# A change to a kernel

A Trainium2 kernel in Tile for eight cores. Each change is traced through the code before it is run; then its result is given, and at the end why.

## The inputs

From the reference program:

~~~python
kernel_name = 'mk_cond_resid_d1_seqx_r4_ac04f9'
~~~

The reference program's inputs, by name, type and shape, before any split over the cores:

~~~text
x: bfloat16 [32, 64, 1024]
cond_512: bfloat16 [32, 128]
L0_cond_weights: bfloat16 [4, 64, 64, 3]
L0_cond_biases: bfloat16 [4, 64]
L0_cond_mod_w: bfloat16 [4, 64, 128]
L0_cond_mod_b: bfloat16 [4, 64]
~~~

## The kernel

This version passes the check below.

~~~python
from contextlib import ExitStack
import concourse.bass as bass
from concourse import mybir
from concourse.libnrt import (
    PhysicalAddress,
    get_dma_mask_from_physical,
    logical_to_physical_core_id,
)
F32 = mybir.dt.float32
BF16 = mybir.dt.bfloat16
ACT = mybir.ActivationFunctionType
OP = mybir.AluOpType
E = mybir.EngineType
L = 1024
PAD = 3
EPS = 1e-8 * 64 * 9
CK = [1.0, 6.0, 15.0, 20.0, 15.0, 6.0, 1.0]
CHUNKS = [(256, 256), (512, 256), (768, 256), (0, 256)]
PIECES = [(252, 516), (516, 772), (772, 1024), (0, 252)]
STORES = [(0, 2, 2, 2), (0, 6, 2, 2), (0, 3, 2, 7), (0, 5, 4, 2), (0, 12, 4, 1)]
STORES += [(1, 2, 4, 1), (1, 6, 6, 1), (1, 12, 4, 1)]
STORES += [(2, 2, 4, 1), (2, 6, 6, 1), (2, 12, 4, 1), (3, 2, 10, 1), (3, 12, 4, 1)]
US = lambda s: range(s[1], s[1] + s[2] * s[3], s[3])
def input_shard_spec():
    ax = ("core_a", "core_b", "hbm")
    return {"x": (ax, None, None), "cond_512": (ax, None)}
def kernel(tc, ins, outs):
    nc = tc.nc
    x, style = ins["x"], ins["cond_512"]
    w, bias = ins["L0_cond_weights"], ins["L0_cond_biases"]
    mw, mb = ins["L0_cond_mod_w"], ins["L0_cond_mod_b"]
    out = outs[0]
    pe, dve, act, pool = nc.tensor, nc.vector, nc.scalar, nc.gpsimd
    H = (slice(0, 64), slice(64, 128))
    with tc.sbuf_pool(name="sb", bufs=1) as sb, tc.psum_pool(name="ps", bufs=1) as ps:
        n_bank, sent = [0], [0]
        def bank(shape, tag):
            n_bank[0] += 1
            return ps.tile(shape, F32, name=f"bk{n_bank[0]}", tag=tag, bufs=1)
        T = lambda shape, dt, name: sb.tile(shape, dt, name=name)
        zero = T([128, 128], BF16, "zero")
        STY = T([128, 128], BF16, "STY")
        MB = T([128, 64], BF16, "MB")
        BI = T([64, 64], BF16, "BI")
        warm = T([128, 1], F32, "warm")
        eps = T([128, 1], F32, "eps")
        mw_sb = T([128, 2, 128], BF16, "mw_sb")
        w_sb = T([128, 4, 192], BF16, "w_sb")
        X = T([128, 2, L], BF16, "X")
        ident = T([128, 128], BF16, "ident")
        I2 = T([128, 64], BF16, "I2")
        CI = T([128, 7, 64], BF16, "CI")
        Y = T([128, 2, L + 2 * PAD], BF16, "Y")
        Ye = T([128, 2, 16], BF16, "Ye")
        Z = T([128, 2, 20], F32, "Z")
        Y2 = T([128, 2, 16], BF16, "Y2")
        Y3 = T([128, 2, 16], F32, "Y3")
        Rcv = [T([128, 7, 2, wd], BF16, f"rcv{j}") for j, (_, wd) in enumerate(CHUNKS)]
        O = [T([128, 2, wd], BF16, f"O{j}") for j, (_, wd) in enumerate(CHUNKS)]
        styT = T([128, 2, 2, 2], BF16, "styT")
        sty8 = styT[:].rearrange("p h a t -> p (h a t)")
        mwT = T([128, 4, 64], BF16, "mwT")
        WT = T([128, 4, 3, 64], BF16, "WT")
        SQ = T([64, 4, 3, 64], BF16, "SQ")
        s2q = T([64, 4, 8], BF16, "s2q")
        s16 = T([128, 4, 4], F32, "s16")
        s_all = T([64, 4, 8], F32, "s_all")
        sq = T([128, 4, 8], F32, "sq")
        dp = T([128, 4, 8], F32, "dp")
        DPOS = {2: 0, 0: 1, 1: 2, 3: 3}
        d16 = lambda l: dp[:, DPOS[l]]
        mbT = T([128, 4], F32, "mbT")
        W1s = T([128, 2, 3, 64], BF16, "W1s")
        WS = T([128, 3, 64], BF16, "WS")
        B0 = T([128, 2, 3, 64], BF16, "B0")
        V = T([128, 2, 5, 64], BF16, "V")
        W2c = T([128, 9, 64], BF16, "W2c")
        G = T([128, 2, 7, 64], BF16, "G")
        e23 = T([128, 2], F32, "e23")
        dd = T([128, 2], F32, "dd")
        db = T([128, 2], F32, "db")
        eb0 = T([128, 2, 2], F32, "eb0")
        es = T([128, 2, 2], F32, "es")
        eb = T([128, 2, 2], F32, "eb")
        sv = T([64, 8], BF16, "sv")
        v3 = T([128, 2], F32, "v3")
        v3b = T([128, 2], BF16, "v3b")
        W3f = T([128, 64], F32, "W3f")
        W3s = T([128, 64], BF16, "W3s")
        XB = T([128, 2, L], F32, "XB")
        XE = T([128, 2, 2, 2], F32, "XE")
        XBe = T([128, 2, 2, 5], BF16, "XBe")
        wv = w[:, :, :, :].rearrange("l o c k -> o l (c k)")
        xv = x[:, :, :].rearrange("(t h) c l -> t (h c) l", h=2)
        wk = lambda rows, l, k: w_sb[rows, l - rows.start // 64].rearrange("p (c k) -> p k c", k=3)[:, k]
        with ExitStack() as stack:
            stack.enter_context(tc.manual_schedule(engines={E.PE, E.DVE, E.Activation, E.Pool, E.SP}))
            S = bank([128, 512], "S")
            E1 = bank([128, 512], "E1")
            pdvw = S[:, 0:256].rearrange("p (l n) -> p l n", l=4)
            pdv = pdvw[:, :, 0:8]
            p_b = S[:, 256:258]
            psvw = E1[:, 0:256].rearrange("p (l n) -> p l n", l=4)
            psv = psvw[:, :, 0:8]
            p_st = E1[:, 256:264].rearrange("p (a h t) -> p a h t", a=2, h=2)
            ec = [b[:, 272:284] for b in (S, E1)]
            ez = [b[:, 300:340].rearrange("p (t s n) -> p t s n", t=2, s=2) for b in (S, E1)]
            e3 = [b[:, 340:364].rearrange("p (t s n) -> p t s n", t=2, s=2) for b in (S, E1)]
            e4 = [b[:, 364:368].rearrange("p (s n) -> p s n", s=2) for b in (S, E1)]
            def smm(dst, lhsT, rhs, start=False, stop=True):
                pe.matmul(dst, lhsT, rhs, start=start, stop=stop, skip_group_check=True)
            def mm2(dst, lhsT, rhs, **kw):
                for c in range(2):
                    pe.matmul(dst[H[c]], lhsT, rhs, **kw)
            def fill(dst, *cols):
                for n in cols:
                    pe.matmul(dst[:, 0:n], zero[:], zero[:, 0:1].to_broadcast([128, n]), start=True, stop=True)
            def fill4(p0, p1, n, rows=(0, 1)):
                for r in rows:
                    for c in range(2):
                        pe.matmul(
                            (p0, p1)[r][H[c], 0:n], zero[H[r], 0:64], zero[H[r], 0:1].to_broadcast([64, n]),
                            start=True, stop=True,
                        )
            dve.memset(STY[:], 0.0)
            dve.memset(zero[:], 0.0)
            dve.memset(MB[:], 0.0)
            dve.memset(eps[:], EPS)
            dve.memset(BI[:], 0.0)
            nc.sync.dma_start(
                out=mw_sb[:], in_=mw[:, :, :].rearrange("l c s -> (l c) s").rearrange("(p a) s -> p a s", a=2)
            )
            nc.scalar.dma_start(out=w_sb[0:64, 2:3], in_=wv[:, 2:3])
            nc.gpsimd.dma_start(out=STY[0:4], in_=style[:, :])
            nc.gpsimd.dma_start(out=MB[0:4], in_=mb[:, :])
            w01 = wv[:, 0:2]
            w01 = bass.AP(w01.tensor, w01.offset, [[64 * 192, 2]] + [list(d) for d in w01.ap])
            nc.sync.dma_start(out=w_sb[:, 0:2], in_=w01)
            nc.scalar.dma_start(out=w_sb[0:64, 3:4], in_=wv[:, 3:4])
            nc.sync.dma_start(out=BI[0:4], in_=bias[:, :])
            nc.sync.dma_start(out=X[:, 0], in_=xv[0])
            nc.sync.dma_start(out=X[:, 1], in_=xv[1])
            act.activation(warm[:], zero[:, 0:1], ACT.Sqrt)
            pool.memset(ident[:], 0.0)
            pool.affine_select(
                out=ident[:], in_=ident[:], compare_op=OP.not_equal, fill=1.0,
                base=0, pattern=[[-1, 128]], channel_multiplier=1,
            )
            cc = stack.enter_context(
                tc.collective(
                    replica_groups=[list(range(8))], shared_outs=[r[:] for r in Rcv], sems=len(STORES) + 1
                )
            )
            for ap in (Ye[:], Z[:], Y2[:], Y3[:], Y[:, :, 0:PAD], Y[:, :, L + PAD :]):
                pool.memset(ap, 0.0)
            dve.tensor_tensor(I2[:], ident[:, 0:64], ident[:, 64:128], op=OP.add)
            FB = bank([128, 512], "E0")
            fill(FB, *[256] * 8, 128)
            p_mw = [bank([128, 128], t) for t in ("b0", "b4")]
            for a in range(2):
                pe.matmul(p_mw[a][:], mw_sb[:, a], ident[:], start=True, stop=True)
            fill(FB, 192)
            pe.matmul(p_st[:, 0], STY[:], ident[:, 0:4], start=True, stop=True)
            pe.matmul(p_st[:, 1], STY[:], ident[:, 0:4].rearrange("p (t h) -> p h t", t=2), start=True, stop=True)
            fill(FB, 192)
            mwv = mwT[:].rearrange("p l c -> p (l c)").rearrange("p (q a) -> p a q", a=2)
            act.copy(mwv[:, 1], p_mw[1][:])
            dve.tensor_copy(mwv[:, 0], p_mw[0][:])
            dve.tensor_copy(styT[:].rearrange("p h a t -> p a h t"), p_st)
            for k in range(7):
                dve.tensor_scalar(CI[:, k], I2[:], CK[k] / 32.0, None, op0=OP.mult)
            p_w2, p_w3m = bank([128, 3, 64], "b1"), bank([128, 256], "b2")
            p_w3, p_mb = p_w3m[:, 0:192].rearrange("p (k o) -> p k o", k=3), p_w3m[:, 192:196]
            p_w01 = bank([128, 2, 3, 64], "b3")
            p_wt = {0: p_w01[:, 0], 1: p_w01[:, 1], 2: p_w2[:], 3: p_w3}
            FB2 = bank([128, 512], "b0")
            def w_transpose(l):
                for k in range(3):
                    mm2(p_wt[l][:, k], wk(H[0], l, k), ident[0:64, 0:64], start=True, stop=True)
                    fill4(None, FB2, 64, (1,))
            w_transpose(2)
            def copies(ap, n):
                return bass.AP(ap.tensor, ap.offset, [list(ap.ap[0]), [0, n], list(ap.ap[1])])
            for i, l in enumerate((2, 3, 1, 0)):
                smm(psvw[H[0], l].rearrange("p (b n) -> p b n", n=8), mwT[:, l], copies(sty8, 8), start=(i == 0), stop=False)
                smm(
                    psvw[H[1], l].rearrange("p (b n) -> p b n", n=4), mwT[:, l], copies(sty8[:, 4:8], 16),
                    start=(i == 0), stop=False,
                )
            for c in range(2):
                smm(psv[H[c]], MB[:], ident[:, 0:4].unsqueeze(2).to_broadcast([128, 4, 8]))
            w_transpose(3)
            act.activation(SQ[:, 2], p_wt[2][0:64], ACT.Square)
            act.activation(s2q[:], psv[0:64], ACT.Square)
            dve.tensor_copy(WT[:, 2], p_wt[2])
            dve.tensor_copy(WT[:, 3], p_wt[3])
            dve.tensor_copy(s16[:], psv[:, :, 0:4])
            dve.tensor_copy(s_all[:], psv[0:64])
            pool.tensor_tensor(SQ[:, 3], WT[0:64, 3], WT[0:64, 3], op=OP.mult)
            pool.tensor_tensor(e23[:], s16[:, 2, 2:4], s16[:, 1, 2:4], op=OP.mult)
            def demod(l):
                i = DPOS[l]
                for k in range(3):
                    for c, rhs, n in ((0, s2q[:, l], 8), (1, s2q[:, l, 4:8], 4)):
                        smm(
                            pdvw[H[c], i].rearrange("p (b n) -> p b n", n=n), SQ[:, l, k], copies(rhs, 64 // n),
                            start=(l == 2 and k == 0), stop=(k == 2),
                        )
            def root(i0, i1):
                act.activation(sq[:, i0:i1], pdv[:, i0:i1], ACT.Sqrt, bias=eps[:])
            def recip(i0, i1):
                dve.reciprocal(dp[:, i0:i1], sq[:, i0:i1])
            w_transpose(0)
            demod(2)
            w_transpose(1)
            for c in range(2):
                smm(p_mb[H[c]], BI[:], ident[0:64, 0:4], start=True)
            root(0, 1)
            act.activation(SQ[:, 0:2], p_w01[0:64], ACT.Square)
            dve.tensor_scalar(WS[:], WT[:, 3], s16[:, 3, 0:1], None, op0=OP.mult)
            recip(0, 1)
            dve.tensor_copy(mbT[:], p_mb)
            dve.tensor_scalar(B0[:, 0], WS[:], d16(2)[:, 0:1], None, op0=OP.mult)
            dve.tensor_scalar(B0[:, 1], WT[:, 3], s16[:, 3, 1:2], d16(2)[:, 1:2], op0=OP.mult, op1=OP.mult)
            for t in range(2):
                act.activation(W1s[:, t], p_wt[0], ACT.Copy, scale=s16[:, 0, 2 + t : 3 + t])
            pA = bank([128, 5, 64], "b4")
            pB = bank([128, 4, 64], "E0")
            for i, t in enumerate((2, 0, 1)):
                for up in (0, 1):
                    par = (up + t) % 2
                    Ks = list(range(par, 7, 2))
                    pos = (Ks[0] - t + 2 - up) // 2
                    for c in range(2):
                        pe.matmul(
                            (pA, pB)[up][H[c], pos : pos + len(Ks)], wk(H[up], 1, t), CI[H[up], par:7:2],
                            start=(i == 0), stop=(i == 2), skip_group_check=True,
                        )
            def edge_scales(i, l):
                pool.tensor_scalar(eb0[:, i], s16[:, l + 1, 0:2], (0.25, 0.125)[i], None, op0=OP.mult)
                pool.tensor_tensor(
                    es[:, i], eb0[:, i], s16[:, 1, 0:2] if i == 0 else d16(2)[:, 0:2], op=OP.mult
                )
                pool.tensor_scalar(eb[:, i], eb0[:, i], mbT[:, l : l + 1], None, op0=OP.mult)
            def xb(j, t, eng):
                a, b = CHUNKS[j][0], sum(CHUNKS[j])
                if eng is act:
                    act.activation(XB[:, t, a:b], X[:, t, a:b], ACT.Identity, bias=mbT[:, 3:4])
                else:
                    eng.tensor_scalar(XB[:, t, a:b], X[:, t, a:b], mbT[:, 3:4], None, op0=OP.add)
            demod(3)
            demod(0)
            demod(1)
            root(1, 4)
            dve.tensor_copy(W2c[:, 0:5], pA[:])
            act.copy(W2c[:, 5:9], pB[:])
            dve.reciprocal(dp[:, 1:3, 0:2], sq[:, 1:3, 0:2])
            pool.tensor_scalar(sv[:], s_all[:, 2], mbT[0:64, 1:2], None, op0=OP.mult)
            pool.tensor_tensor(W3f[:], WT[:, 3, 0], WT[:, 3, 1], op=OP.add)
            pool.tensor_tensor(W3s[:], W3f[:], WT[:, 3, 2], op=OP.add)
            xe_src = X[:].rearrange("p t (a b) -> p t a b", b=2)[:, :, 0:512:511]
            pool.tensor_scalar(XE[:], xe_src, mbT[:, 3:4], None, op0=OP.add)
            pool.tensor_tensor(dd[:], d16(0)[:, 0:2], d16(1)[:, 0:2], op=OP.mult)
            pool.tensor_scalar(db[:], d16(1)[:, 0:2], mbT[:, 0:1], None, op0=OP.mult)
            pV = [bank([128, 5, 64], t) for t in ("b0", "b2")]
            for t3 in range(3):
                for r in range(2):
                    for c in range(2):
                        pe.matmul(
                            pV[r][H[c], t3 : t3 + 3], wk(H[r], 2, t3), B0[H[r], c],
                            start=(t3 == 0), stop=(t3 == 2), skip_group_check=True,
                        )
            def conv1_taps(j, p, qs):
                c0, c1 = PIECES[j]
                for q in qs:
                    lo, hi = max(c0, -q), min(c1, L - q)
                    for r in range(2):
                        for c in range(2):
                            pe.matmul(
                                p[r][H[c], lo - c0 : hi - c0], W1s[H[r], c, q + 1], X[H[r], c, lo + q : hi + q],
                                start=(q == 0), stop=(q == 1), skip_group_check=True,
                            )
            def conv1(j, tags, qs=(0, -1, 1)):
                p = [bank([128, 512], t) for t in tags]
                conv1_taps(j, p, qs)
                return p
            pc = [bank([128, 512], t) for t in ("b1", "b3")]
            fill4(*pc, 128)
            conv1_taps(0, pc, (0, -1, 1))
            for k in range(3):
                for c in range(2):
                    smm(p_b[H[c]], WT[0:64, 2, k], sv[:, 4 * c : 4 * c + 2], stop=(k == 2))
            fill4(pc[0][:, 272:], pc[1][:, 272:], 240)
            def v_evac(s0):
                dve.tensor_scalar(V[:, 0, s0:5:2], pV[0][:, s0:5:2], e23[:, 0:1], None, op0=OP.mult)
                act.activation(V[:, 1, s0:5:2], pV[1][:, s0:5:2], ACT.Copy, scale=e23[:, 1:2])
            v_evac(0)
            v_evac(1)
            dve.scalar_tensor_tensor(v3[:], p_b, 2.0, d16(2)[:, 0:2], op0=OP.mult, op1=OP.mult)
            pool.tensor_scalar(v3[:], v3[:], mbT[:, 2:3], None, op0=OP.add)
            pool.tensor_tensor(v3b[:], v3[:], s16[:, 3, 0:2], op=OP.mult)
            xb(0, 0, pool)
            edge_scales(0, 1)
            def conv1_out(j, p, both=False):
                c0, c1 = PIECES[j]
                src = [p[r][:, 0 : c1 - c0] for r in range(2)]
                dst = [Y[:, r, PAD + c0 : PAD + c1] for r in range(2)]
                if not both:
                    dve.tensor_scalar(dst[0], src[0], dd[:, 0:1], db[:, 0:1], op0=OP.mult, op1=OP.add)
                for r in range(0 if both else 1, 2):
                    act.activation(dst[r], src[r], ACT.Identity, scale=dd[:, r : r + 1], bias=db[:, r : r + 1])
            pG = [bank([128, 7, 64], t) for t in ("b4", "E0")]
            us = [-2, 0, 2, 4, 6, -1, 1, 3, 5]
            for i, u in enumerate(us):
                s0 = u % 2
                ns = 3 if s0 == 0 else 2
                q0 = (s0 + u - 4) // 2 + 3
                for r in range(2):
                    for c in range(2):
                        pe.matmul(
                            pG[r][H[c], q0 : q0 + ns], W2c[H[r], i], V[H[r], c, s0:5:2],
                            start=(i == 0), stop=(i == 8), skip_group_check=True,
                        )
            conv1_out(0, pc)
            pc1 = conv1(1, ("b0", "b2"))
            fill4(pc1[0][:, 272:], pc1[1][:, 272:], 160)
            for qs in (slice(2, 4), slice(0, 2), slice(4, 7)):
                dve.tensor_copy(G[:, 0, qs], pG[0][:, qs])
                act.copy(G[:, 1, qs], pG[1][:, qs])
            dve.reciprocal(dp[:, 3, 2:4], sq[:, 3, 2:4])
            conv1_out(1, pc1)
            xb(0, 1, act)
            xb(1, 0, pool)
            def main(j, tags):
                c0, wd = CHUNKS[j]
                p = [bank([128, wd], t) for t in tags]
                for r in range(2):
                    for c in range(2):
                        pe.matmul(
                            p[r][H[c]], W3s[H[r]], v3b[H[r], c : c + 1].to_broadcast([64, wd]), start=True, stop=False
                        )
                for i, q in enumerate((3, 2, 0, 1, 4, 5, 6)):
                    for r in range(2):
                        for c in range(2):
                            pe.matmul(
                                p[r][H[c]], G[H[r], c, q], Y[H[r], c, c0 + q : c0 + q + wd],
                                start=False, stop=(i == 6),
                            )
                return p
            def finish(j, p, ts=(0, 1)):
                c0, wd = CHUNKS[j]
                lo, hi = (2 if c0 == 0 else 0), (wd - 2 if c0 + wd == L else wd)
                for r in ts:
                    dve.scalar_tensor_tensor(
                        O[j][:, r, lo:hi], p[r][:, lo:hi], d16(3)[:, 2 + r : 3 + r], XB[:, r, c0 + lo : c0 + hi],
                        op0=OP.mult, op1=OP.add,
                    )
            def rcv_part(s):
                j, u, n, step = s
                return Rcv[j][:].rearrange("p r t c -> p (r t) c")[:, u - 2 : u - 2 + step * (n - 1) + 1 : step]
            def send(j, t0=0, t1=2, last=False):
                sem = lambda r: next(cc.sems[i] for i, s in enumerate(STORES) if s[0] == j and 2 * r + t0 in US(s))
                sent[0] += 1
                for arm in tc.SwitchCoreId([E.Pool], n=256):
                    rank = arm.logical % 8
                    node = arm.node_id_4
                    phys = [logical_to_physical_core_id(arm.logical - rank + i, node) for i in range(8)]
                    if rank:
                        mask = get_dma_mask_from_physical(phys[rank], phys[0])
                        pa = PhysicalAddress.from_phys(phys[0], node_id=node)
                        cc.remote_dma(
                            Rcv[j][:, rank - 1, t0:t1], O[j][:, t0:t1], remote_sem=sem(rank),
                            pid=pa.pnc, routing_id=pa.rid,
                            dma_engine_mask=mask, local_sem=cc.sems[-1],
                        )
                        if last:
                            cc.wait_inc(
                                cc.sems[-1], sent[0] * mask.bit_count(),
                                acquire_for_writing=[o[:] for o in O], block_collective=True,
                            )
                    else:
                        cc.wait_entry_barrier(synchronizes=[Rcv[j][:, :, t0:t1]])
                        if j:
                            c0, wd = CHUNKS[j]
                            pool.dma_start(out=ov[:, 0:2, c0 : c0 + wd], in_=O[j][:])
                        for i, s in enumerate(STORES):
                            if s[0] == j and max(u % 2 for u in US(s)) == t1 - 1:
                                n = 0
                                for r in range(1, 8):
                                    parts = sum(2 * r + t in US(s) for t in range(2)) // (1 if j == 0 else 2)
                                    n += parts * get_dma_mask_from_physical(phys[r], phys[0]).bit_count()
                                cc.wait_inc(cc.sems[i], n, acquire=[rcv_part(s)])
            ov = out[:, :, :].rearrange("(q h) c l -> (h c) q l", h=2)
            pid, pid_act = nc.sync.partition_id(), nc.scalar.partition_id()
            def store_own(j):
                c0, wd = CHUNKS[j]
                nc.scalar.dma_start(out=ov[:, 0:2, c0 : c0 + wd], in_=O[j][:], cond=(pid_act == 0))
            def store(i, on_act=False):
                j, u, n, step = STORES[i]
                c0, wd = CHUNKS[j]
                eng, me = (nc.scalar, pid_act) if on_act else (nc.sync, pid)
                dst = ov[:, u : u + step * (n - 1) + 1 : step, c0 : c0 + wd]
                eng.dma_start(out=dst, in_=rcv_part(STORES[i]), cond=(me == 0))
            def scale_edge(dst, src, i, n):
                for r in range(2):
                    for t in range(2):
                        d_ = sides(dst[:, t : t + 1])[H[r], 0]
                        s_, sc, bi = src[r][H[r], t, :, 0:n], es[H[r], i, t : t + 1], eb[H[r], i, t : t + 1]
                        if r:
                            act.activation(d_, s_, ACT.Identity, scale=sc, bias=bi)
                        else:
                            dve.tensor_scalar(d_, s_, sc, bi, op0=OP.mult, op1=OP.add)
            def blur(dst, src4, n, nm):
                a = T([128, 2, 2, n], F32, nm + "a")
                b = T([128, 2, 2, n], F32, nm + "b")
                dve.tensor_tensor(a[:], src4[:, :, :, 1 : 1 + n], src4[:, :, :, 2 : 2 + n], op=OP.add)
                dve.tensor_tensor(b[:], src4[:, :, :, 0:n], src4[:, :, :, 3 : 3 + n], op=OP.add)
                dve.scalar_tensor_tensor(dst, a[:], 3.0, b[:], op0=OP.mult, op1=OP.add)
            sides = lambda ap: ap.rearrange("p t (s e) -> p t s e", s=2)
            p0 = main(0, ("b1", "b3"))
            for i, q in enumerate((0, -1, 1)):
                n, o_ = (6, 0) if q == 0 else (5, (1 - q) // 2)
                for r in range(2):
                    for c in range(2):
                        src = X[H[r], c, o_ + q : o_ + q + n]
                        src = bass.AP(src.tensor, src.offset, [list(src.ap[0]), [1018, 2], [1, n]])
                        smm(
                            ec[r][H[c]].rearrange("p (s n) -> p s n", s=2)[:, :, o_ : o_ + n], W1s[H[r], c, q + 1],
                            src, stop=(i == 2),
                        )
            for t in range(2):
                act.activation(Ye[:, t, 1:13], ec[t], ACT.Identity, scale=dd[:, t : t + 1], bias=db[:, t : t + 1])
            xb(1, 1, act)
            for t in range(2):
                finish(0, p0, (t,))
                send(0, t, t + 1)
            edge_scales(1, 2)
            store_own(0)
            store(0)
            store(2)
            store(3)
            store(4)
            p1 = main(1, ("b4", "E0"))
            for r in range(2):
                for k, o_, n, a in ((0, 0, 5, 1), (2, 0, 5, 0), (1, 1, 4, 1)):
                    pe.matmul(
                        ez[r][H[r], :, :, o_ : o_ + 2 * n - 1 : 2], wk(H[r], 1, k), sides(Ye[:])[H[r], :, :, a : a + n],
                        start=(r == 1 and k == 0), stop=(k == 1), skip_group_check=True,
                    )
            xb(2, 0, act)
            pc = conv1(2, ("b0", "b2"))
            finish(1, p1)
            send(1)
            conv1_out(2, pc)
            scale_edge(Z[:, :, 1:19], ez, 0, 9)
            store(1, on_act=True)
            for i in range(5, 8):
                store(i)
            blur(sides(Y2[:, :, 1:15]), sides(Z[:]), 7, "b2")
            pc = conv1(3, ("b1", "b3"))
            conv1_out(3, pc, both=True)
            p2 = main(2, ("b0", "b2"))
            for r in range(2):
                for k in range(3):
                    pe.matmul(
                        e3[r][H[r]], WT[H[r], 2, k], sides(Y2[:])[H[r], :, :, k : k + 6],
                        start=False, stop=(k == 2), skip_group_check=True,
                    )
            xb(2, 1, act)
            finish(2, p2, (0,))
            scale_edge(Y3[:, :, 2:14], e3, 1, 6)
            blur(XBe[:], sides(Y3[:]), 5, "b3")
            p3 = main(3, ("b4", "E0"))
            finish(2, p2, (1,))
            xb(3, 0, act)
            xb(3, 1, act)
            for k in range(3):
                for r in range(2):
                    for c in range(2):
                        pe.matmul(
                            e4[r][H[c]], WT[H[r], 3, k], XBe[H[r], c, :, k : k + 3 : 2],
                            start=(r == 1 and k == 0), stop=(k == 2), skip_group_check=True,
                        )
            def edge_out(sd, j, a):
                for r in range(2):
                    dve.scalar_tensor_tensor(
                        O[j][:, r, a : a + 2], e4[r][:, sd], d16(3)[:, 2 + r : 3 + r], XE[:, r, sd],
                        op0=OP.mult, op1=OP.add,
                    )
            edge_out(1, 2, CHUNKS[2][1] - 2)
            send(2)
            for i in range(8, 11):
                store(i)
            edge_out(0, 3, 0)
            finish(3, p3)
            send(3, last=True)
            store(11)
            store(12)
~~~

## The check

Each version is built for the chip and then run in the instruction-level simulator with its race detector on. The run must end, and the outputs must be finite and agree with the reference within bounds. A version can fail by a data race, a semaphore race, a deadlock, NaN or inf, wrong values, a read of memory that it has not written, or a refusal by the build. The simulator fills memory that was never written with NaN and refuses most reads of bytes that still belong to an earlier tile. Tile gives a tile its slot at its first write; tiles of one tag take their slots in the order in which the code first writes them, while other ready work may be reordered; a deadlock over slots is found when the kernel is built.

## Change 1, to the kernel above

~~~diff
--- before.py
+++ after.py
@@ -136,7 +136,7 @@
             w01 = wv[:, 0:2]
             w01 = bass.AP(w01.tensor, w01.offset, [[64 * 192, 2]] + [list(d) for d in w01.ap])
             nc.sync.dma_start(out=w_sb[:, 0:2], in_=w01)
-            nc.scalar.dma_start(out=w_sb[0:64, 3:4], in_=wv[:, 3:4])
+            nc.sync.dma_start(out=w_sb[0:64, 3:4], in_=wv[:, 3:4])
             nc.sync.dma_start(out=BI[0:4], in_=bias[:, :])
             nc.sync.dma_start(out=X[:, 0], in_=xv[0])
             nc.sync.dma_start(out=X[:, 1], in_=xv[1])
@@ -170,10 +170,11 @@
             for k in range(7):
                 dve.tensor_scalar(CI[:, k], I2[:], CK[k] / 32.0, None, op0=OP.mult)
             p_w2, p_w3m = bank([128, 3, 64], "b1"), bank([128, 256], "b2")
-            p_w3, p_mb = p_w3m[:, 0:192].rearrange("p (k o) -> p k o", k=3), p_w3m[:, 192:196]
+            p_w3 = p_w3m[:, 0:192].rearrange("p (k o) -> p k o", k=3)
             p_w01 = bank([128, 2, 3, 64], "b3")
             p_wt = {0: p_w01[:, 0], 1: p_w01[:, 1], 2: p_w2[:], 3: p_w3}
             FB2 = bank([128, 512], "b0")
+            p_mb = FB2[:, 128:132]
             def w_transpose(l):
                 for k in range(3):
                     mm2(p_wt[l][:, k], wk(H[0], l, k), ident[0:64, 0:64], start=True, stop=True)
@@ -189,12 +190,13 @@
                 )
             for c in range(2):
                 smm(psv[H[c]], MB[:], ident[:, 0:4].unsqueeze(2).to_broadcast([128, 4, 8]))
+            w_transpose(0)
             w_transpose(3)
             act.activation(SQ[:, 2], p_wt[2][0:64], ACT.Square)
             act.activation(s2q[:], psv[0:64], ACT.Square)
             dve.tensor_copy(WT[:, 2], p_wt[2])
+            dve.tensor_copy(s16[:], psv[:, :, 0:4])
             dve.tensor_copy(WT[:, 3], p_wt[3])
-            dve.tensor_copy(s16[:], psv[:, :, 0:4])
             dve.tensor_copy(s_all[:], psv[0:64])
             pool.tensor_tensor(SQ[:, 3], WT[0:64, 3], WT[0:64, 3], op=OP.mult)
             pool.tensor_tensor(e23[:], s16[:, 2, 2:4], s16[:, 1, 2:4], op=OP.mult)
@@ -210,7 +212,6 @@
                 act.activation(sq[:, i0:i1], pdv[:, i0:i1], ACT.Sqrt, bias=eps[:])
             def recip(i0, i1):
                 dve.reciprocal(dp[:, i0:i1], sq[:, i0:i1])
-            w_transpose(0)
             demod(2)
             w_transpose(1)
             for c in range(2):
@@ -248,9 +249,9 @@
                     act.activation(XB[:, t, a:b], X[:, t, a:b], ACT.Identity, bias=mbT[:, 3:4])
                 else:
                     eng.tensor_scalar(XB[:, t, a:b], X[:, t, a:b], mbT[:, 3:4], None, op0=OP.add)
-            demod(3)
             demod(0)
             demod(1)
+            demod(3)
             root(1, 4)
             dve.tensor_copy(W2c[:, 0:5], pA[:])
             act.copy(W2c[:, 5:9], pB[:])
~~~

### Trace

1. Hunks in order.
 - The load of `w_sb[0:64, 3:4]` moves from the scalar queue to the sync queue, after `w01`.
 - `p_mb` moves from `p_w3m[:, 192:196]` (tag b2) to `FB2[:, 128:132]` (tag b0).
 - `w_transpose(0)` (bank b3, fills in FB2) now runs before `w_transpose(3)`.
 - The `s16` copy precedes the `WT[:, 3]` copy on the vector engine.
 - The old `w_transpose(0)` call is removed.
 - `demod(3)` moves behind `demod(0)` and `demod(1)` (bank S).

2. Moved DMA. It writes rows 0..63 of layer slot 3; `w01` writes slots 0 and 1, and the other scalar load writes slot 2. The bytes are disjoint. Tile tracks the write to `w_sb`, so the transposes `wk(H[0], 3, k)` still wait for its completion. The sync queue's issue depends on nothing the tensor engine produces, so no cycle arises.

3. Moved `w_transpose(0)`. It reads `w_sb[0:64, 0]`, loaded by `w01`, and writes `p_w01[:, 0]`. `w_transpose(1)` later writes `p_w01[:, 1]` with `start=True`. Does that clear lose layer 0? By the Trainium skill's PSUM page `first_mm` clears bits, not data, and nothing accumulates there. The first reader, `act.activation(SQ[:, 0:2], p_w01[0:64], ...)`, comes after both. Values stand.

4. Copies. `s16` reads `psv` in E1, finished by the `MB` matmuls. The pool product `e23` and the later `WS` still follow it. The scalar engine's `s2q` also reads E1, before `s16` in code order, so same-bank tracking orders the pair without a cycle.

5. Demodulation order. `demod(2)` is still first, with `start` only at `l == 2 and k == 0`. Its three siblings write positions 1, 2 and 3, whose bits are clear, so k=0 overwrites and k=1, 2 add, in any order. `demod(3)` needs `SQ[:, 3]` from pool, `demod(0)` needs `SQ[:, 0:2]` after `root(0, 1)`; both producers depend only on earlier tensor work. `root(1, 4)` follows all.

6. Slot of FB2. Its new last reader is `dve.tensor_copy(mbT[:], p_mb)`. The next b0 tile is `pV[0]`, whose matmuls need `B0`, written after that copy on the same engine. The wait can be met. Columns 128..131 of all 128 partitions are written by the two halves before the read, so no NaN arises. No later fill touches FB2.

7. Are all writers of FB2 safe beside one another? `w_transpose` calls `fill4(None, FB2, 64, (1,))`, so r=1: operands `zero[H[1], 0:64]`, partitions 64..127, row tile at 64, outputs `FB2[H[0], 0:64]` and `FB2[H[1], 0:64]`. The new writer is `smm(p_mb[H[c]], BI[:], ident[0:64, 0:4], start=True)`: `BI` has 64 partitions from 0, row tile at 0, outputs `FB2[H[c], 128:132]`. Same 2 KiB bank, same quadrants, different row tiles.

8. Run the end by hand. `w_transpose(1)`, k=2: two transposes in row tile 0 into b3, then fill c=0 and fill c=1 (row tile 64, 64 columns each), then at once `p_mb` c=0 and c=1 (row tile 0, 4 columns each). Nothing on the tensor queue lies between the fills and `p_mb`. Does queue order separate them? The skill's PSUM page says different row tiles may not access one bank at the same time and software must synchronise them; its measurement reports a collision at four or more fp32 columns. The tensor engine page gives row-tiled matmuls starting about 4 ns apart, so in-order start and finish leaves them overlapping. Tile gives two tensor instructions queue order only, so no semaphore falls between fill and `p_mb`.

9. Did the earlier placement share this? In `p_w3m` the transposes read `w_sb[0:64]` and `ident[0:64]`, row tile 0, the same as `BI`. Other split-row groups, `pV[r]`, `pG[r]`, `ec[r]` and `(pA, pB)[up]` among them, give each row half its own bank. FB2 is now the bank with two halves back to back.

10. Weighing: slots, bits, written bytes and dependencies close. The fill against `p_mb` in bank b0 does not; it occurs early, before any output, and nothing orders the two row tiles. The forecast is a PSUM bank conflict reported as a data race. What remains uncertain is only whether the detector models row-tile overlap; otherwise the values would be right.

Verdict before the run: it fails with a data race (chance of passing: 20 in 100).

### Result

The version failed with a data race.

~~~text
concourse.bass_interp.WorkerRaceCondition: Worker process crashed during simulation: 1 (exit code 1), 2 (exit code 1), 3 (exit code 1), 4 (exit code 1), 5 (exit code 1), 6 (exit code 1), 7 (exit code 1), 8 (exit code 1)
Worker 1 raised bass_rust.PsumBankConflict: PSUM bank conflict (core 0): PE WRITE(bk9_219) and the earlier PE WRITE(bk9_219) both use PSUM bank 3, partitions 0-31, and nothing orders them: the earlier instruction is PE instruction #156 and engine PE is only synchronized with PE instructions through #74. PSUM collision: two Tensor Engine matmuls from different row tiles (stationary operands at SBUF partitions 64 and 0, tiling mode 64x64) write the same PSUM bank quadrant (partitions 0-63 and 0-63) without ordering. The PE array runs different row tiles of one tiling mode concurrently; on trn2 t [cut]
Prior Instruction I-290 :  PE Matmult out=[dt.float32@bk9_219_set:[[512, 64], [1, 64]]] in=[dt.bfloat16@zero_100_set+8192:[[128, 64], [0, 64]], dt.bfloat16@zero_100_set+8192:[[128, 64], [1, 64]]] start_tensor_calc=True stop_tensor_calc=True tile_size=(64, 64) tile_position=(64, 0) ldweights=False  layer=timed_kernel
Current Instruction I-292 :  PE Matmult out=[dt.float32@bk9_219_set+128:[[512, 64], [1, 4]]] in=[dt.bfloat16@ident_109_set:[[128, 64], [1, 4]], dt.bfloat16@BI_103_set:[[64, 64], [1, 64]]] start_tensor_calc=True stop_tensor_calc=True tile_size=(64, 64) tile_position=(0, 0) ldweights=False  layer=timed_kernel
Prior Instruction Traceback:
File "kernel.py", line 216, in kernel
w_transpose(1)
File "kernel.py", line 181, in w_transpose
fill4(None, FB2, 64, (1,))
File "kernel.py", line 121, in fill4
pe.matmul(
~~~

## Trying a fix

Steps 7 and 8 found it. Prior I-290 (PE #156) is the last fill of `w_transpose(1)`, position (64, 0), in `bk9_219`, bank 3; current I-292 is a `p_mb` matmul from `BI`, position (0, 0). Running the fills from row half 0 gives FB2 one row tile and keeps `p_mb` there.

~~~diff
--- before.py
+++ after.py
@@ -179,5 +179,5 @@
                 for k in range(3):
                     mm2(p_wt[l][:, k], wk(H[0], l, k), ident[0:64, 0:64], start=True, stop=True)
-                    fill4(None, FB2, 64, (1,))
+                    fill4(FB2, None, 64, (0,))
             w_transpose(2)
             def copies(ap, n):
~~~

All FB2 writers, 24 fills and the two `p_mb` matmuls, then use row tile 0, so queue order is enough. The fills read `zero[0:64]`, which is written, and stay in columns 0 to 63, clear of 128 to 131. The transposes share that row tile and use other banks. `pV[0]` also writes b0 from row tile 0. The moved demodulation and copies keep their dependencies; a fault hidden later in the kernel is the remaining, small risk. Chance of passing: 90 in 100.

The patched version passed the check.

The pass confirms that one row tile for all writers of FB2 closes the fault; the patched version was not run on a chip. It cures, keeps every line of the change and adds no semaphore, but gives up the overlap of fills in row tile 64 with transposes in row tile 0. By the code, putting `p_mb` back in `p_w3m[:, 192:196]` should also do, but that was not run. "the last fill" is false: I-290 writes partitions 0-63, so it is the c=0 fill, and the c=1 fill follows.

## Why change 1 failed

The deciding rule is in the message and in the Trainium skill's PSUM page: different row tiles of one tiling mode may not write one bank quadrant unsynchronised. The page measured error 1004 at four or more columns per matmul, so the fault is not only the simulator's; this kernel was not run on a chip. Before the change `p_mb` shared its tile only with the layer 3 transposes, which read rows 0-63 as `BI` does.

The trace in hindsight. Steps 7 and 8 decided it and hold: they found neither a semaphore nor a shared row tile between the fills and `p_mb`. Step 9 correctly found the old protection in `p_w3m`. The result settles the doubt left in step 10: the detector does model row-tile overlap. The patched version passed with `p_mb` still in FB2, so the column range and the bank's slot were sound, as step 6 held. Whether the values of the failing version would otherwise be right was not run.

To carry over. When a small matmul output is moved into another PSUM bank, compare the start partition of its stationary operand with that of every neighbouring matmul of its tiling mode into that bank and quadrant; queue order does not separate different row tiles of one tiling mode, even for throwaway fills.
